# A change to a kernel

A Trainium2 kernel in raw Bass. Each change is traced through the code before it is run; then its result is given, and at the end why.

## The inputs

From the reference program:

~~~python
kernel_name = 'mk_seq_postln_d1_jaxref_r4_ed1e14'
~~~

The reference program's inputs, by name, type and shape:

~~~text
L0_attn_x: float32 [8, 512, 256]
L0_attn_Wqkv: float32 [256, 768]
L0_attn_Wout: float32 [256, 256]
L0_ffn_w1_w: float32 [1024, 256]
L0_ffn_w1_s: float32 [1024]
L0_ffn_w2_w: float32 [1024, 256]
L0_ffn_w2_s: float32 [1024]
L0_ffn_h1_w: float32 [1024, 1024]
L0_ffn_h1_s: float32 [1024]
L0_ffn_h2_w: float32 [1024, 1024]
L0_ffn_h2_s: float32 [1024]
L0_ffn_w3_w: float32 [256, 1024]
L0_ffn_w3_s: float32 [256]
~~~

## The kernel

This version passes the check below. Parts that the changes do not touch are left out, as marked.

~~~python
from contextlib import ExitStack
import numpy as np
import concourse.bass as bass
from concourse import mybir
ALU = mybir.AluOpType
ACT = mybir.ActivationFunctionType
AX = mybir.AxisListType
F32 = mybir.dt.float32
F32R = mybir.dt.float32r
U8 = mybir.dt.uint8
P = 128
NB = 8
TB = 512
NT = TB // P
D = 256
KD = D // P
H = 16
HD = D // H
HALF = HD // 2
HID = 1024
KH = HID // P
WINDOW = 128
EPS = 1e-5
MASKED = 3e38
GH = 4
NG = H // GH
STEPS = NG * NT
SLOT = 64
PARTS = 3 * HD
H8 = H // 2
NQK = 3
QK_A = (6 - 16, 13 - 16)
QK_B = (8 - 16, 14 - 16)
V_STEP = (3 - 16, 4 - 16)
HEAD_STEP = (7, 11, 15, 19)
PROJ_STEP = (21, 21)
TURN_STEP = (23, 23)
LOAD_X = 10
SPLIT_X = 17 - 32
QK_LOAD = (13 - 16, 13 - 16, 3, 4)
QK_STORES = 4 * 16
EARLY = (("P", 0), ("N", 0))
LAG_NORM, LAG_TURN, LAG_WEIGH = 2, 3, 4
NPROB = 3
FFN_AT = 24
STEP_PIECES = 3
UNITS = 24
GLU_UNITS = 16
SILU_STEP = {0: (0, 1), 1: (2, 3), 3: (4, 5), 4: (6, 7)}
GATE_EARLY = {1: (0,), 4: (4, 5), 5: (6,)}
GATE_LATE = {1: (1,), 2: (2, 3), 5: (7,)}
HIGH_STEP = {1: (0,), 2: (1,), 3: (2, 3), 4: (4, 5), 5: (6,), 6: (7,)}
H1_STEP = (8, 8, 10, 11, 12, 14, 15, 16)
H_FIRST = ((0, 0), (0, 1), (0, 2), (1, 0), (1, 1), (1, 2), (0, 3), (1, 3))
SLOTS = 12
NRING = 3
SLOT_COLS = 4 * 2 * P
SLOT_STEP = (-2, -1, 0, 2, 3, 4, 6, 8, 8, 10, 11, 12)
RAW_STEP = (3, 6, 9) + tuple(FFN_AT + (4 * j - 6) // 3 for j in range(NRING, SLOTS))
STEP_END = FFN_AT + 16 * NB + 1
WH2_STEP = (112, 114, 116, 118, 16 * NB + 1, 16 * NB + 2, 16 * NB + 3, 16 * NB + 5)
W3_STEP = 16 * NB + 6
W3_SPLIT = 16 * NB + 22
H1_LOAD = 16 * NB + 13
FIRST_ROPE = (1, 2)
HALVES = (slice(0, TB // 2), slice(TB // 2, TB))
WO_STEP = 6
def att_block(T, step):
    b, r = divmod(T - step, STEPS)
    return b if r == 0 and 0 <= b < NB else None
def ffn_block(T, step=0):
    return att_block(T, FFN_AT + step)
def misc_uses(T, early):
    uses = []
    for kind, steps in (("A", QK_A), ("B", QK_B), ("V", V_STEP), ("P", PROJ_STEP), ("N", TURN_STEP)):
        for n, step in enumerate(steps):
            b = att_block(T, step)
            if b is not None and (b > 0 or step >= 0) and ((kind, n) in EARLY) == early:
                uses.append((kind, b, n))
    return uses
def misc_order():
    order = []
    for T in range(FFN_AT + 16 * NB):
        order += misc_uses(T, True) + misc_uses(T, False)
    return order
MISC = misc_order()
MISC_NO = {use: n for n, use in enumerate(MISC)}
def glu_unit(m, up):
    return 4 * (m // 2) + 2 * up + m % 2
def unit_of(idx):
    if idx < GLU_UNITS:
        return ("U" if idx % 4 >= 2 else "G"), 2 * (idx // 4) + idx % 2
    return "H", idx - GLU_UNITS
def slot_units(j):
    return 4 * (j + 1) if j < 4 else GLU_UNITS + j - 3
def wait_count(eng, sem, count):
    if count > 0:
        eng.wait_ge(sem, count)
def build(nc, x, xT, wqkv, wout, wffn, wh2, w3, s1, s2, sh1, sh2, s3, cos, sin, lower, upper, bias, ident, out):
    x_v = x.rearrange("(b t p) d -> b p t d", b=NB, t=NT)
    out_v = out.rearrange("(b t p) d -> b p t d", b=NB, t=NT)
    with ExitStack() as ctx:
        def scratch(name, shape, dt=F32):
            return nc.dram_tensor(name, shape, dt, kind="Internal").ap()
        w_hi_d = scratch("w_hi_d", (SLOTS, P, SLOT_COLS))
        w_lo_d = scratch("w_lo_d", (SLOTS, P, SLOT_COLS))
        qk_d = scratch("qk_d", (2, 2 * H8, HALF, 3, 2, TB))
        x1_d = scratch("x1_d", (NB, P, NT, D))
        h1_d = scratch("h1_d", (NB, P, KH, TB))
        base = (nc.sbuf_base + 63) // 64 * 64
        cursor = [base]
        def sb(name, shape, dt=F32, at=None):
            size = int(np.prod(shape[1:])) * (1 if dt == U8 else 4)
            if at is None:
                at = cursor[0]
                cursor[0] += (size + 31) // 32 * 32
            return nc.alloc_sbuf_tensor_at(name, shape, dt, offset=at)
        def bank(name):
            return ctx.enter_context(nc.psum_tensor(name, [P, 512], F32))
        def sem(name):
            return ctx.enter_context(nc.semaphore(name))
        s1_s, s2_s, sh1_s, sh2_s = (sb(n, [P, KH]) for n in ("s1_s", "s2_s", "sh1_s", "sh2_s"))
        s3_s = sb("s3_s", [P, D])
        ident_s = sb("ident_s", [P, P])
        neg_half = sb("neg_half", [P, 4])
        s1_half, s12_half = sb("s1_half", [P, KH]), sb("s12_half", [P, KH])
        stats = sb("stats", [P, 4, 6])
        meanvar = sb("meanvar", [P, 4, 2])
        vareps, rstd0, rsq, rstd = (sb(n, [P, 4]) for n in ("vareps", "rstd0", "rsq", "rstd"))
        cstats = sb("cstats", [P, 4, 6])
        cmeanvar = sb("cmeanvar", [P, 4, 2])
        ring_at = cursor[0]
        ring_hi, ring_lo, ring_raw = [], [], []
        for i in range(NRING):
            ring_hi.append(sb(f"ring_hi{i}", [P, SLOT_COLS], F32R))
            ring_raw.append(sb(f"ring_raw{i}", [P, SLOT_COLS], at=cursor[0]))
            ring_lo.append(sb(f"ring_lo{i}", [P, SLOT_COLS], F32R))
        ring_end = cursor[0]
        bx_hi, bx_lo = sb("bx_hi", [P, KD, TB], F32R), sb("bx_lo", [P, KD, TB], F32R)
        zone_h0 = cursor[0]
        h0_hi, h0_lo = sb("h0_hi", [P, KH, TB], F32R), sb("h0_lo", [P, KH, TB], F32R)
        zone_h0_end = cursor[0]
        silu_s = [sb(f"silu_s{i}", [P, TB]) for i in range(2)]
        h0_s = [sb(f"h0_s{i}", [P, TB]) for i in range(2)]
        h1_s = [sb(f"h1_s{i}", [P, TB]) for i in range(2)]
        zone_q = cursor[0]
        wq_hi, wq_lo = sb("wq_hi", [P, KD, 3 * D], F32R), sb("wq_lo", [P, KD, 3 * D], F32R)
        cos_s, sin_s = sb("cos_s", [P, TB]), sb("sin_s", [P, TB])
        xT_hi = sb("xT_hi", [P, KD, TB], F32R)
        xT_raw = sb("xT_raw", [P, KD, TB], at=cursor[0])
        xT_lo = sb("xT_lo", [P, KD, TB], F32R)
        rope_p, rope_q = sb("rope_p", [P, 2, TB]), sb("rope_q", [P, 2, TB])
        qk_hi = sb("qk_hi", [P, 2, TB], F32R)
        zone_slots = cursor[0]
        qk_s = [sb(f"qk_s{i}", [P, 2, 2, TB], F32R) for i in range(NQK)]
        v_s = [sb(f"v_s{i}", [P, NT, H, HD, 2]) for i in range(2)]
        merged_s = [sb(f"merged_s{i}", [P, GH, P]) for i in range(2)]
        prob = [sb(f"prob{i}", [P, GH, P]) for i in range(NPROB)]
        probT = [sb(f"probT{j}", [P, GH, 2 * P]) for j in range(NT)]
        low = [sb(f"low{i}", [P, GH]) for i in range(2)]
        total = [sb(f"total{i}", [P, GH]) for i in range(2)]
        inv = [sb(f"inv{i}", [P, GH]) for i in range(2)]
        head_hi = [sb(f"head_hi{i}", [P, TB], F32R) for i in range(2)]
        head_lo = [sb(f"head_lo{i}", [P, TB], F32R) for i in range(2)]
        attT_hi, attT_lo = sb("attT_hi", [P, KD, TB], F32R), sb("attT_lo", [P, KD, TB], F32R)
        wo_hi, wo_lo = sb("wo_hi", [P, KD, D], F32R), sb("wo_lo", [P, KD, D], F32R)
        x_s = sb("x_s", [P, NT, D])
        bias_s = sb("bias_s", [P, P])
        take_s, lower_s, upper_s = (sb(n, [P, P], U8) for n in ("take_s", "lower_s", "upper_s"))
        a_end = cursor[0]
        assert a_end <= nc.sbuf_usable_end, a_end
        cursor[0] = zone_h0
        wq_f = sb("wq_f", [P, KD, 3 * D])
        wo_f = sb("wo_f", [P, KD, D])
        lower_f, upper_f = sb("lower_f", [P, P]), sb("upper_f", [P, P])
        assert cursor[0] <= zone_h0_end
        cursor[0] = zone_q
        wh2_hi, wh2_lo, wh2_raw = [], [], []
        for m in range(KH):
            wh2_hi.append(sb(f"wh2_hi{m}", [P, HID], F32R))
            wh2_raw.append(sb(f"wh2_raw{m}", [P, HID], at=cursor[0]))
            wh2_lo.append(sb(f"wh2_lo{m}", [P, HID], F32R))
            assert m != 3 or cursor[0] <= zone_slots
        w3_hi = sb("w3_hi", [P, KH, D], F32R)
        w3_raw = sb("w3_raw", [P, KH, D], at=cursor[0])
        w3_lo = sb("w3_lo", [P, KH, D], F32R)
        h1_hi, h1_lo = [None, None], [None, None]
        h1_hi[0], h1_lo[0] = sb("h1_hi0", [P, KH, TB], F32R), sb("h1_lo0", [P, KH, TB], F32R)
        h1_in = [sb(f"h1_in{i}", [P, TB]) for i in range(4)]
        assert cursor[0] <= a_end, (cursor[0], a_end)
        cursor[0] = zone_h0
        h1_hi[1], h1_lo[1] = sb("h1_hi1", [P, KH, TB], F32R), sb("h1_lo1", [P, KH, TB], F32R)
        assert cursor[0] <= zone_h0_end
        cursor[0] = ring_at
        h2_s = [sb(f"h2_s{i}", [P, TB]) for i in range(2)]
        h2_hi = [sb(f"h2_hi{i}", [P, TB], F32R) for i in range(2)]
        h2_lo = [sb(f"h2_lo{i}", [P, TB], F32R) for i in range(2)]
        x1_s = sb("x1_s", [P, NT, D])
        y_s = sb("y_s", [P, NT, D])
        assert cursor[0] <= ring_end
        banks = [bank(f"bank{i}") for i in range(8)]
        ps_ffn = banks[0:3]
        ps_score = banks[3:5]
        ps_probT, ps_head, ps_misc = banks[5], banks[6], banks[7]
        ps_first = {("A", 0): banks[0], ("B", 0): banks[1], ("A", 1): banks[2], ("B", 1): banks[6],
                    ("V", 0): banks[7], ("V", 1): banks[5]}
        ps_y = banks[3:5]
        N_CONST = 11
        const_in, const_set, zero_set = sem("const_in"), sem("const_set"), sem("zero_set")
        wattn_in = [sem("wq0_in"), sem("wq1_in"), sem("wo_in")]
        wattn_hi, wattn_split = sem("wattn_hi"), sem("wattn_split")
        xT_in, xT_hi_ready, xT_ready = sem("xT_in"), sem("xT_hi_ready"), sem("xT_ready")
        x_in = sem("x_in")
        first_done, misc_done = sem("first_done"), sem("misc_done")
        rope_read, rope_sum, qk_high, qk_low = sem("rope_read"), sem("rope_sum"), sem("qk_high"), sem("qk_low")
        qk_out = sem("qk_out")
        qk_in = [sem(f"qk_in{i}") for i in range(NQK)]
        v_ready = sem("v_ready")
        score_done, copied, merged, low_ready = sem("score_done"), sem("copied"), sem("merged"), sem("low_ready")
        exp_done, probT_done, mask_done = sem("exp_done"), sem("probT_done"), sem("mask_done")
        head_done, head_read = sem("head_done"), sem("head_read")
        inv_ready, prob_ready = sem("inv_ready"), sem("prob_ready")
        head_hi_ready, att_in = sem("head_hi_ready"), [sem("att_in0"), sem("att_in1")]
        res_read = sem("res_read")
        stats_ready, mean_ready, rstd_step, rstd_ready = (
            sem("stats_ready"), sem("mean_ready"), sem("rstd_step"), sem("rstd_ready"))
        x1_ready, x1_out = sem("x1_ready"), sem("x1_out")
        bx_hi_ready, bx_ready = sem("bx_hi_ready"), sem("bx_ready")
        w_in = [sem(f"w_in{i}") for i in range(NRING)]
        w_hi_ready, w_split = sem("w_hi_ready"), sem("w_split")
        w_out = [sem(f"w_out{i}") for i in range(NRING)]
        ffn_done, tanh_ready, silu_ready, gate_ready = (
            sem("ffn_done"), sem("tanh_ready"), sem("silu_ready"), sem("gate_ready"))
        h0_hi_ready, h0_split, h1_ready = sem("h0_hi_ready"), sem("h0_split"), sem("h1_ready")
        h1_out = [sem("h1_out0"), sem("h1_out1")]
        wh2_in = [sem(f"wh2_in{m}") for m in range(KH)]
        w3_in, w3_scaled = sem("w3_in"), sem("w3_scaled")
        wc_hi, wc_split = sem("wc_hi"), sem("wc_split")
        h1_in_s = [sem(f"h1_in_s{i}") for i in range(4)]
        gelu_ready, h1_hi_ready, h1_split = sem("gelu_ready"), sem("h1_hi_ready"), sem("h1_split")
        h2_mm, h2_ready, h2_hi_ready, h2_split = sem("h2_mm"), sem("h2_ready"), sem("h2_hi_ready"), sem("h2_split")
        w3_done, y_done, y_sum = sem("w3_done"), sem("y_done"), sem("y_sum")
        cstats_ready, cmean_ready, crstd_step, crstd_ready = (
            sem("cstats_ready"), sem("cmean_ready"), sem("crstd_step"), sem("crstd_ready"))
        x1_in, y_ready, y_out = sem("x1_in"), sem("y_ready"), [sem("y_out0"), sem("y_out1")]
        def w_count(b, j):
            return 16 * (j // NRING + 1) if b == 0 else 16 * 4 + 32 * ((SLOTS * (b - 1) + j) // NRING + 1)
        def qk_count(g):
            return 64 * (g // NQK + 1) + (20 * 16 if g % NQK == 0 else 0)
        def first_group_high(eng, r):
            for j in range(2):
                at = HALF * (r + 2 * j)
                lo = SLOT * r
                q, k = qk_hi[at:at + HALF].bitcast(F32), qk_hi[64 + at:64 + at + HALF].bitcast(F32)
                eng.dma_start(qk_s[0][lo:lo + 16, 0, j].bitcast(F32), q).then_inc(qk_in[0], 16)
                eng.dma_start(qk_s[0][lo + 16:lo + 32, 0, j].bitcast(F32), q).then_inc(qk_in[0], 16)
                eng.dma_start(qk_s[0][lo:lo + 16, 1, j].bitcast(F32), k).then_inc(qk_in[0], 16)
                eng.dma_start(qk_s[0][lo + 32:lo + 48, 1, j].bitcast(F32), k).then_inc(qk_in[0], 16)
        def first_group_low(eng, r):
            for j in range(2):
                at = HALF * (r + 2 * j)
                lo = SLOT * r
                eng.dma_start(qk_s[0][lo + 32:lo + 48, 0, j].bitcast(F32), rope_q[at:at + HALF]).then_inc(qk_in[0], 16)
                eng.dma_start(qk_s[0][lo + 16:lo + 32, 1, j].bitcast(F32),
                              rope_q[64 + at:64 + at + HALF]).then_inc(qk_in[0], 16)
        block = ctx.enter_context(nc.Block())
        @block.sync
        def _(sp):
# ... lines 269 to 276 left out
            def store_high(b, hf):
                n = 2 * b + hf
                sp.wait_ge(qk_high, n + 1)
                if b > 0:
                    for g in range(4 * (b - 1) + 2 * hf, 4 * (b - 1) + 2 * hf + 2):
                        sp.wait_ge(qk_in[g % NQK], qk_count(g))
                for rows, parts in ((slice(0, 64), slice(0, 2)), (slice(64, 128), slice(0, 3, 2))):
                    sp.dma_start(rows_d[hf][rows, parts],
                                 qk_hi[rows].bitcast(F32).unsqueeze(1).broadcast_to([64, 2, 2, TB])
                                 ).then_inc(qk_out, 16)
            def store_low(b, hf):
                sp.wait_ge(qk_low, 2 * b + hf + 1)
                sp.dma_start(rows_d[hf][0:64, 2], rope_q[0:64]).then_inc(qk_out, 16)
                sp.dma_start(rows_d[hf][64:128, 1], rope_q[64:128]).then_inc(qk_out, 16)
            def load_qk(b, hg):
                g, hf = 4 * b + hg, hg // 2
                sp.wait_ge(qk_out, QK_STORES * (2 * b + hf + 1))
                wait_count(sp, score_done, 8 * (g - 2))
                for qk in range(2):
                    for r in range(2):
                        h0 = qk * H8 + 4 * (hg % 2) + r
                        src = qk_d[hf, h0:h0 + 3:2].rearrange("j e s a t -> (e s a) j t")
                        sp.dma_start(qk_s[g % NQK][SLOT * r:SLOT * r + PARTS, qk].bitcast(F32),
                                     src).then_inc(qk_in[g % NQK], 16)
            def load_xT(b):
                sp.wait_ge(misc_done, MISC_NO["B", b - 1, 1] + 1)
                sp.dma_start(xT_raw[:], xT[b]).then_inc(xT_in, 16)
            def load_x(b):
                if b > 0:
                    sp.wait_ge(misc_done, MISC_NO["N", b - 1, 1] + 1)
                    sp.wait_ge(x1_out, 16 * b)
                sp.dma_start(x_s[:], x_v[b]).then_inc(x_in, 16)
            def store_x1(b):
                sp.wait_ge(x1_ready, 2 * b + 2)
                sp.dma_start(x1_d[b], x_s[:]).then_inc(x1_out, 16)
            def move_heads(b, hg):
                g = NG * b + hg
                sp.wait_ge(head_read, g + 1)
                if b > 0:
                    sp.wait_ge(misc_done, MISC_NO["P", b - 1, 1] + 1)
                rows = slice(64 * (hg % 2), 64 * (hg % 2) + 64)
                for dst, src in ((attT_hi, head_hi), (attT_lo, head_lo)):
                    sp.dma_start(dst[rows, hg // 2, :].bitcast(F32),
                                 src[g % 2][0:P:2, :].bitcast(F32)).then_inc(att_in[g % 2], 16)
            def load_weights(b, j):
                i = j % NRING
                wait_count(sp, ffn_done, UNITS * b + (slot_units(j - NRING) if j >= NRING else
                                                      slot_units(j + SLOTS - NRING) - UNITS))
                if b == 0:
                    wait_count(sp, w_out[i], 32 * (j // NRING))
                    sp.dma_start(ring_raw[i][:], wffn[j]).then_inc(w_in[i], 16)
                    return
                if b == 1:
                    sp.wait_ge(w_out[i], 32 * 4)
                sp.dma_start(ring_hi[i][:].bitcast(F32), w_hi_d[j]).then_inc(w_in[i], 16)
                sp.dma_start(ring_lo[i][:].bitcast(F32), w_lo_d[j]).then_inc(w_in[i], 16)
            def store_weights(j):
                i = j % NRING
                sp.wait_ge(w_split, j + 1)
                sp.dma_start(w_hi_d[j], ring_hi[i][:].bitcast(F32)).then_inc(w_out[i], 16)
                sp.dma_start(w_lo_d[j], ring_lo[i][:].bitcast(F32)).then_inc(w_out[i], 16)
            def store_h1(b, m):
                sp.wait_ge(h1_ready, KH * b + m + 1)
                sp.dma_start(h1_d[b, :, m, :], h1_s[m % 2][:]).then_inc(h1_out[m % 2], 16)
            def load_h1(b, k):
                wait_count(sp, h1_split, KH * b + k - 3)
                sp.dma_start(h1_in[k % 4][:], h1_d[b, :, k, :]).then_inc(h1_in_s[k % 4], 16)
# ... lines 344 to 354 left out
            def load_wh2(m):
                if m == 0:
                    sp.wait_ge(misc_done, MISC_NO["B", NB - 1, 1] + 1)
                    sp.wait_ge(rope_read, 4 * NB)
                if m == 3:
                    sp.wait_ge(qk_out, QK_STORES * 2 * NB)
                if m == 4:
                    sp.wait_ge(score_done, 2 * STEPS * NB)
                if m == 7:
                    sp.wait_ge(head_done, STEPS * NB)
                sp.dma_start(wh2_raw[m][:], wh2[m]).then_inc(wh2_in[m], 16)
            for T in range(STEP_END):
# ... lines 367 to 374 left out
                for hg in range(NG):
                    b = att_block(T, HEAD_STEP[hg])
                    if b is not None:
                        move_heads(b, hg)
# ... lines 379 to 382 left out
                for hf in range(2):
                    b = att_block(T, QK_B[hf] + 3)
                    if b is not None and b > 0:
                        store_high(b, hf)
                    b = att_block(T, QK_B[hf] + 4)
                    if b is not None and b > 0:
                        store_low(b, hf)
# ... lines 390 to 394 left out
                if b is not None and b >= 2:
                    load_xT(b)
                b = att_block(T, TURN_STEP[1])
                if b is not None:
                    store_x1(b)
# ... lines 400 to 415 left out
            def results_c(b):
                for pair in range(2):
                    t = slice(2 * pair, 2 * pair + 2)
                    sp.wait_ge(y_ready, 2 * b + pair + 1)
                    sp.dma_start(out_v[b][:, t], y_s[:, t]).then_inc(y_out[pair], 16)
# ... lines 421 to 436 left out
        def _(pe):
            def passes(w_h, w_l, a_h, a_l):
                return (w_h, a_h), (w_h, a_l), (w_l, a_h)
            def project_qk(acc, hf, second, kc):
                at = 2 * P * hf + P * second
                for n, (w, a) in enumerate(passes(wq_hi[:, kc, at:at + P], wq_lo[:, kc, at:at + P],
                                                  xT_hi[:, kc, :], xT_lo[:, kc, :])):
                    mm = pe.matmul(acc[:, :], w, a, start=(kc == 0 and n == 0), stop=(kc == KD - 1 and n == 2))
                return mm
            def project_v(acc, pair, kc):
                for u in range(2):
                    t = slice((2 * pair + u) * P, (2 * pair + u + 1) * P)
                    for n, (w, a) in enumerate(passes(wq_hi[:, kc, 2 * D:3 * D], wq_lo[:, kc, 2 * D:3 * D],
                                                      xT_hi[:, kc, t], xT_lo[:, kc, t])):
                        mm = pe.matmul(acc[:, u * D:(u + 1) * D], a, w, start=(kc == 0 and u == 0 and n == 0),
                                       stop=(kc == KD - 1 and n == 2), skip_group_check=True)
                return mm
            def project_out(pair):
                for u in range(2):
                    t = slice((2 * pair + u) * P, (2 * pair + u + 1) * P)
                    for kc in range(KD):
                        for n, (w, a) in enumerate(passes(wo_hi[:, kc, :], wo_lo[:, kc, :],
                                                          attT_hi[:, kc, t], attT_lo[:, kc, t])):
                            mm = pe.matmul(ps_misc[:, u * D:(u + 1) * D], a, w,
                                           start=(u == 0 and kc == 0 and n == 0),
                                           stop=(kc == KD - 1 and n == 2), skip_group_check=True)
                return mm
# ... lines 464 to 513 left out
            def prob_transpose(T):
                pe.wait_ge(prob_ready, T + 1)
                if T == 0:
                    pe.wait_ge(v_ready, 2)
                else:
                    pe.wait_ge(mask_done, T)
                for c in range(GH):
                    mm = pe.transpose(ps_probT[:, c * P:(c + 1) * P], prob[T % NPROB][:, c, :], ident_s[:, :])
                mm.then_inc(probT_done, 1)
# ... lines 523 to 536 left out
            def weigh_behind(T):
                b, s = divmod(T, STEPS)
                i = s % NT
                if i == 0:
                    return
                pe.wait_ge(mask_done, T + 1)
                weigh(b, s // NT, i - 1)
                if i == NT - 1:
                    weigh(b, s // NT, i)
            def bank_free(b, idx):
                if idx < 3 and b == 0:
                    pe.wait_ge(rope_read, 4)
                    return
                if idx < 3:
                    pe.wait_ge(h1_ready, KH * (b - 1) + 5 + idx + 1)
                    return
                kind, m = unit_of(idx - 3)
                read = {"G": silu_ready, "U": gate_ready, "H": h1_ready}[kind]
                pe.wait_ge(read, KH * b + m + 1)
            def ring_ready(b, j):
                if b == 0:
                    pe.wait_ge(w_split, j + 1)
                else:
                    pe.wait_ge(w_in[j % NRING], w_count(b, j))
# ... lines 561 to 589 left out
            def warm(a, w, count):
                for _ in range(count):
                    pe.matmul(ps_ffn[2][:, :], a, w, start=True, stop=True)
# ... lines 593 to 612 left out
            for T in range(STEP_END):
                if T < STEPS * NB:
                    scores(T)
                if LAG_WEIGH <= T < STEPS * NB + LAG_WEIGH:
                    weigh_behind(T - LAG_WEIGH)
                if LAG_TURN <= T < STEPS * NB + LAG_TURN:
                    prob_transpose(T - LAG_TURN)
                for use in misc_uses(T, True):
                    misc(*use)
                if T == FIRST_ROPE[1]:
                    pe.wait_ge(rope_read, 3)
                b, f = divmod(T - FFN_AT, STEPS)
                if 0 <= b < NB:
                    for q in range(STEP_PIECES * f, STEP_PIECES * f + STEP_PIECES):
# ... lines 627 to 646 left out
            def second(b, m, acc, tok):
                for k in range(KH):
                    if m == 0:
                        pe.wait_ge(h1_split, KH * b + k + 1)
                    for n, (w, a) in enumerate(passes(wh2_hi[m][:, k * P:(k + 1) * P], wh2_lo[m][:, k * P:(k + 1) * P],
                                                      h1_hi[b % 2][:, k, tok], h1_lo[b % 2][:, k, tok])):
                        mm = pe.matmul(acc[:, tok], w, a, start=(k == 0 and n == 0), stop=(k == KH - 1 and n == 2))
                mm.then_inc(h2_mm, 1)
# ... lines 655 to 677 left out
        def _(act):
            def stage_v(b, pair, src):
                wait_count(act, head_done, STEPS * (b - 1))
                dst = v_s[b % 2][:, 2 * pair:2 * pair + 2].rearrange("p t h d x -> p (t h d) x")
                act.activation(dst[:, :, 0], src[:, :], ACT.Copy).then_inc(v_ready, 1)
            def qk_top(b, hf):
                n = 2 * b + hf
                act.wait_ge(rope_sum, n + 1)
                wait_count(act, qk_out, QK_STORES * n)
                act.activation(qk_hi[:], rope_p[:], ACT.Copy).then_inc(qk_high, 1)
            def copy_scores(T):
                for r in range(2):
                    act.wait_ge(score_done, 2 * T + r + 1)
                    wait_count(act, exp_done, T - 1)
                    act.activation(merged_s[T % 2][:, r::2, :],
                                   ps_score[r][:, :].rearrange("p (h n) -> p h n", h=2)[:, :, P:2 * P],
                                   ACT.Copy).then_inc(copied, 1)
            def exponentials(T):
                act.wait_ge(low_ready, T + 1)
                wait_count(act, probT_done, T - NPROB + 1)
                wait_count(act, inv_ready, T - 1)
                for c in range(GH):
                    a = act.activation(prob[T % NPROB][:, c, :], merged_s[T % 2][:, c, :], ACT.Exp,
                                       bias=low[T % 2][:, c:c + 1], scale=-1.0,
                                       accum_out=total[T % 2][:, c:c + 1])
                a.then_inc(exp_done, 1)
            def head_top(b, hg):
                g = NG * b + hg
                act.wait_ge(head_done, NT * (g + 1))
                wait_count(act, att_in[g % 2], 32 * (g // 2))
                act.activation(head_hi[g % 2][:, :], ps_head[:, :], ACT.Copy).then_inc(head_hi_ready, 1)
            def bx_top(b, kc):
                act.wait_ge(misc_done, MISC_NO["N", b, kc] + 1)
                wait_count(act, ffn_done, UNITS * (b - 1) + GLU_UNITS)
                act.activation(bx_hi[:, kc, :], ps_misc[:, :], ACT.Copy).then_inc(bx_hi_ready, 1)
            def gate_tanh(b, m):
                act.wait_ge(ffn_done, UNITS * b + glu_unit(m, 0) + 1)
                wait_count(act, gate_ready, KH * b + m - 1)
                act.activation(silu_s[m % 2][:], ps_ffn[glu_unit(m, 0) % 3][:, :], ACT.Tanh,
                               scale=s1_half[:, m:m + 1]).then_inc(tanh_ready, 1)
            def h0_top(b, m):
                act.wait_ge(gate_ready, KH * b + m + 1)
                wait_count(act, ffn_done, UNITS * b)
                act.activation(h0_hi[:, m, :], h0_s[m % 2][:], ACT.Copy).then_inc(h0_hi_ready, 1)
            def h1_copy(b, m):
                idx = GLU_UNITS + m
                act.wait_ge(ffn_done, UNITS * b + idx + 1)
                wait_count(act, h1_out[m % 2], 16 * (KH // 2 * b + m // 2))
                act.activation(h1_s[m % 2][:], ps_ffn[idx % 3][:, :], ACT.Copy).then_inc(h1_ready, 1)
            def weight_top(j):
                act.wait_ge(w_in[j % NRING], w_count(0, j))
                act.activation(ring_hi[j % NRING][:], ring_raw[j % NRING][:], ACT.Copy).then_inc(w_hi_ready, 1)
            def split_h1(b, k):
                act.wait_ge(h1_in_s[k % 4], 16 * (KH // 4 * b + k // 4 + 1))
                act.activation(h1_in[k % 4][:], h1_in[k % 4][:], ACT.Gelu,
                               scale=sh1_s[:, k:k + 1]).then_inc(gelu_ready, 1)
                act.wait_ge(gelu_ready, KH * b + k + 1)
                wait_count(act, h2_mm, KH * (b - 1))
                if b == 1:
                    act.wait_ge(ffn_done, UNITS * NB)
                act.activation(h1_hi[b % 2][:, k, :], h1_in[k % 4][:], ACT.Copy).then_inc(h1_hi_ready, 1)
# ... lines 739 to 753 left out
            for T in range(STEP_END):
                f = (T - FFN_AT) % STEPS
                b = ffn_block(T, f)
                a = att_block(T, TURN_STEP[1] + 1)
                if a is not None:
                    bx_top(a, 1)
                if T < STEPS * NB and T % NT:
                    copy_scores(T)
                for n in range(2):
                    a = att_block(T, V_STEP[n] + 1)
                    if a is not None and a > 0:
                        act.wait_ge(misc_done, MISC_NO["V", a, n] + 1)
# ... lines 766 to 768 left out
                for m in HIGH_STEP.get(f, ()):
                    if b is not None:
                        h0_top(b, m)
                a = att_block(T, TURN_STEP[0])
                if a is not None:
                    bx_top(a, 0)
                for hg in range(NG):
                    a = att_block(T, HEAD_STEP[hg])
                    if a is not None:
                        head_top(a, hg)
# ... lines 779 to 782 left out
                for hf in range(2):
                    a = att_block(T, QK_B[hf] + 2)
                    if a is not None and a > 0:
                        qk_top(a, hf)
# ... lines 787 to 826 left out
        def _(dve):
            def rope_first(b, hf, src):
                n = 2 * b + hf
                wait_count(dve, qk_low, n)
                wait_count(dve, qk_out, QK_STORES * n)
                dve.tensor_tensor(rope_p[:, 0, :], src[:, :], cos_s[:], ALU.mult)
                dve.tensor_tensor(rope_q[:, 1, :], src[:, :], sin_s[:], ALU.mult).then_inc(rope_read, 1)
            def rope_second(src):
                dve.tensor_tensor(rope_q[:, 0, :], src[:, :], sin_s[:], ALU.mult)
                dve.tensor_tensor(rope_p[:, 1, :], src[:, :], cos_s[:], ALU.mult).then_inc(rope_read, 1)
# ... lines 837 to 853 left out
            def masks(T):
                b, s = divmod(T, STEPS)
                g, i = T // NT, s % NT
                turned = ps_probT[:, :].rearrange("p (c n) -> p c n", c=GH)
                dve.wait_ge(probT_done, T + 1)
                wait_count(dve, head_done, NT * (g - 1) + i + 1)
                dve.nop(nofuse=True)
                op = dve.copy_predicated(probT[i][:, :, 0:P], lower_s[:].unsqueeze(1).broadcast_to([P, GH, P]), turned)
                if i > 0:
                    op = dve.copy_predicated(probT[i - 1][:, :, P:2 * P],
                                             upper_s[:].unsqueeze(1).broadcast_to([P, GH, P]), turned)
                op.then_inc(mask_done, 1)
            def inverse(T):
                dve.wait_ge(exp_done, T + 1)
                wait_count(dve, prob_ready, T - 1)
                dve.reciprocal(inv[T % 2][:], total[T % 2][:]).then_inc(inv_ready, 1)
            def head_low(b, hg):
                g = NG * b + hg
                dve.wait_ge(head_hi_ready, g + 1)
                dve.tensor_tensor(head_lo[g % 2][:, :], ps_head[:, :], head_hi[g % 2][:, :].bitcast(F32),
                                  ALU.subtract).then_inc(head_read, 1)
            def residual(b, pair):
                dve.wait_ge(misc_done, MISC_NO["P", b, pair] + 1)
                if pair == 0:
                    dve.wait_ge(x_in, 16 * (b + 1))
                r = x_s[:, 2 * pair:2 * pair + 2, :]
                dve.tensor_tensor(r, ps_misc[:, :].rearrange("p (t d) -> p t d", t=2), r,
                                  ALU.add).then_inc(res_read, 1)
                dve.wait_ge(res_read, 2 * b + pair + 1)
                statistics(x_s, stats, meanvar, pair, b, stats_ready, mean_ready)
            def statistics(src, raw, mv, pair, b, stats_sem, mean_sem):
                for u in range(2):
                    dve.bn_stats(raw[:, 2 * pair + u, :], src[:, 2 * pair + u, :]).then_inc(stats_sem, 1)
                dve.wait_ge(stats_sem, 2 * (2 * b + pair) + 2)
                dve.nop(nofuse=True)
                for u in range(2):
                    dve.bn_aggr(mv[:, 2 * pair + u, :], raw[:, 2 * pair + u, :]).then_inc(mean_sem, 1)
            def normed(src, mv, pair, b, rstd_sem, ready):
                dve.wait_ge(rstd_sem, 2 * b + pair + 1)
                for u in range(2):
                    t = 2 * pair + u
                    op = dve.tensor_scalar(src[:, t, :], src[:, t, :], mv[:, t, 0:1], rstd[:, t:t + 1],
                                           ALU.subtract, ALU.mult)
                op.then_inc(ready, 1)
            def bx_low(b, kc):
                dve.wait_ge(bx_hi_ready, KD * b + kc + 1)
                dve.tensor_tensor(bx_lo[:, kc, :], ps_misc[:, :], bx_hi[:, kc, :].bitcast(F32),
                                  ALU.subtract).then_inc(bx_ready, 1)
            def swish(b, m):
                dve.wait_ge(tanh_ready, KH * b + m + 1)
                dve.scalar_tensor_tensor(silu_s[m % 2][:], silu_s[m % 2][:], 1.0,
                                         ps_ffn[glu_unit(m, 0) % 3][:, :], ALU.add, ALU.mult).then_inc(silu_ready, 1)
            def gating(b, m):
                dve.wait_ge(ffn_done, UNITS * b + glu_unit(m, 1) + 1)
                dve.wait_ge(silu_ready, KH * b + m + 1)
                wait_count(dve, h0_split, KH * b + m - 1)
                dve.scalar_tensor_tensor(h0_s[m % 2][:], ps_ffn[glu_unit(m, 1) % 3][:, :], s12_half[:, m:m + 1],
                                         silu_s[m % 2][:], ALU.mult, ALU.mult).then_inc(gate_ready, 1)
            def x_top(b):
                dve.wait_ge(xT_in, 16 * (b + 1))
                dve.tensor_copy(xT_hi[:], xT_raw[:]).then_inc(xT_hi_ready, 1)
            def split_h1(b, k):
                dve.wait_ge(h1_hi_ready, KH * b + k + 1)
                dve.tensor_tensor(h1_lo[b % 2][:, k, :], h1_in[k % 4][:], h1_hi[b % 2][:, k, :].bitcast(F32),
                                  ALU.subtract).then_inc(h1_split, 1)
# ... lines 919 to 945 left out
            for T in range(STEP_END):
                f = (T - FFN_AT) % STEPS
                b = ffn_block(T, f)
                if LAG_NORM <= T < STEPS * NB + LAG_NORM:
                    inverse(T - LAG_NORM)
                if b is not None:
                    for m in GATE_EARLY.get(f, ()):
                        gating(b, m)
                for hf in range(2):
                    a = att_block(T, QK_A[hf] + 1)
                    if a is not None and a > 0:
                        dve.wait_ge(misc_done, MISC_NO["A", a, hf] + 1)
                        rope_first(a, hf, ps_misc)
                    a = att_block(T, QK_B[hf] + 1)
                    if a is not None and a > 0:
                        dve.wait_ge(misc_done, MISC_NO["B", a, hf] + 1)
# ... lines 962 to 965 left out
                if T == FIRST_ROPE[1]:
                    dve.wait_ge(first_done, 4)
                    rope_second(ps_first["B", 1])
                a = att_block(T, PROJ_STEP[1] + 1)
                if a is not None:
                    residual(a, 1)
                a = att_block(T, TURN_STEP[1] + 1)
                if a is not None:
                    bx_low(a, 1)
                if T < STEPS * NB:
                    merge(T)
                if LAG_TURN <= T < STEPS * NB + LAG_TURN:
                    masks(T - LAG_TURN)
                a = att_block(T, PROJ_STEP[0])
                if a is not None:
                    residual(a, 0)
                a = att_block(T, PROJ_STEP[0] + 1)
                if a is not None:
                    normed(x_s, meanvar, 0, a, rstd_ready, x1_ready)
                a = att_block(T, TURN_STEP[0])
                if a is not None:
                    bx_low(a, 0)
                for hg in range(NG):
                    a = att_block(T, HEAD_STEP[hg])
                    if a is not None:
                        head_low(a, hg)
                if b is not None:
                    for m in GATE_LATE.get(f, ()):
                        gating(b, m)
                    for m in SILU_STEP.get(f, ()):
                        swish(b, m)
                a = att_block(T, PROJ_STEP[1] + 1)
                if a is not None:
                    normed(x_s, meanvar, 1, a, rstd_ready, x1_ready)
# ... lines 1000 to 1018 left out
            def out_rows(b, pair):
                dve.wait_ge(y_done, 2 * b + pair + 1)
                if pair == 0:
                    dve.wait_ge(x1_in, 16 * (b + 1))
                wait_count(dve, y_out[pair], 16 * b)
                dve.tensor_tensor(y_s[:, 2 * pair:2 * pair + 2, :], ps_y[pair][:, :].rearrange("p (t d) -> p t d", t=2),
                                  x1_s[:, 2 * pair:2 * pair + 2, :], ALU.add).then_inc(y_sum, 1)
                dve.wait_ge(y_sum, 2 * b + pair + 1)
                statistics(y_s, cstats, cmeanvar, pair, b, cstats_ready, cmean_ready)
# ... lines 1028 to 1048 left out
        def _(pool):
            def rotate(b, hf):
                n = 2 * b + hf
                pool.wait_ge(rope_read, 2 * n + 2)
                pool.tensor_tensor(rope_p[:, 0, :], rope_p[:, 0, :], rope_q[:, 0, :], ALU.subtract)
                pool.tensor_tensor(rope_p[:, 1, :], rope_p[:, 1, :], rope_q[:, 1, :], ALU.add).then_inc(rope_sum, 1)
            def qk_bottom(b, hf):
                n = 2 * b + hf
                pool.wait_ge(qk_high, n + 1)
                pool.wait_ge(rope_sum, n + 1)
                pool.tensor_tensor(rope_q[:].bitcast(F32R), rope_p[:], qk_hi[:].bitcast(F32),
                                   ALU.subtract).then_inc(qk_low, 1)
            def x_bottom(b):
                pool.wait_ge(xT_hi_ready, b + 1)
                pool.tensor_tensor(xT_lo[:], xT_raw[:], xT_hi[:].bitcast(F32), ALU.subtract).then_inc(xT_ready, 1)
            def h0_bottom(b, m):
                pool.wait_ge(h0_hi_ready, KH * b + m + 1)
                pool.tensor_tensor(h0_lo[:, m, :], h0_s[m % 2][:], h0_hi[:, m, :].bitcast(F32),
                                   ALU.subtract).then_inc(h0_split, 1)
            def weight_bottom(j):
                pool.wait_ge(w_hi_ready, j + 1)
                pool.tensor_tensor(ring_lo[j % NRING][:], ring_raw[j % NRING][:], ring_hi[j % NRING][:].bitcast(F32),
                                   ALU.subtract).then_inc(w_split, 1)
# ... lines 1072 to 1089 left out
            def normalise(T):
                pool.wait_ge(inv_ready, T + 1)
                p = prob[T % NPROB]
                pool.tensor_tensor(p[:], p[:], inv[T % 2][:].unsqueeze(2).broadcast_to([P, GH, P]),
                                   ALU.mult).then_inc(prob_ready, 1)
            def scale_w3():
                pool.wait_ge(w3_in, 16)
                pool.tensor_tensor(w3_raw[:], w3_raw[:], s3_s[:].unsqueeze(1).broadcast_to([P, KH, D]),
                                   ALU.mult).then_inc(w3_scaled, 1)
# ... lines 1099 to 1102 left out
            for T in range(STEP_END):
                f = (T - FFN_AT) % STEPS
                b = ffn_block(T, f)
                if LAG_NORM <= T < STEPS * NB + LAG_NORM:
                    normalise(T - LAG_NORM)
                for hf in range(2):
                    a = att_block(T, QK_B[hf] + 1)
                    if a is not None and a > 0:
                        rotate(a, hf)
                if T == FIRST_ROPE[1]:
                    rotate(0, 1)
                a = att_block(T, PROJ_STEP[0])
                if a is not None:
                    inverse_deviation(a, 0, meanvar, mean_ready, rstd_step, rstd_ready)
                a = att_block(T, PROJ_STEP[1] + 1)
                if a is not None:
                    inverse_deviation(a, 1, meanvar, mean_ready, rstd_step, rstd_ready)
# ... lines 1120 to 1122 left out
                for hf in range(2):
                    a = att_block(T, QK_B[hf] + 2)
                    if a is not None and a > 0:
                        qk_bottom(a, hf)
# ... lines 1127 to 1155 left out
def kernel(**inputs):
# ... lines 1157 to 1160 left out
    def chunks(w, k):
        return w.reshape(-1, P, k, P).transpose(0, 3, 2, 1)
    def pairs(w):
        return chunks(w, KD).reshape(KH // 2, 2, P, KD, P).transpose(0, 2, 1, 3, 4)
# ... lines 1165 to 1182 left out
    for name, array in arrays.items():
        array = np.ascontiguousarray(array)
        feed[f"in_{name}"] = array
        args[name] = nc.dram_tensor(f"in_{name}", array.shape, mybir.dt.from_np(array.dtype), kind="ExternalInput").ap()
    out = nc.dram_tensor("out_0", (NB * TB, D), F32, kind="ExternalOutput").ap()
# ... lines 1188 to 1191 left out
~~~

## The check

Each version is built for the chip and then run in the instruction-level simulator with its race detector on. The run must end, and the outputs must be finite and agree with the reference within bounds. A version can fail by a data race, a semaphore race, a deadlock, NaN or inf, wrong values, a read of memory that it has not written, or a refusal by the build. The simulator fills memory that was never written with NaN and refuses most reads of bytes that still belong to an earlier tile. The race detector takes semaphore waits and drains, with what follows from them, as order. Queue order serves between TensorE's matmuls and transposes, except in the row-tile case below; on another engine it does not order a compute instruction's write after an earlier compute instruction's read, whatever the distance. It also counts as data races, when nothing orders them, two engines on one PSUM bank and 32-partition quadrant, reads included; two matmuls from different row tiles of one tiling mode into one bank and quadrant; and two Pool instructions in which different Q7 cores both read or both write the same 16 partitions, the cores being counted from each operand's start partition. A wait on an engine's compute instruction covers its earlier compute instructions. Most reads of SBUF or PSUM bytes last written under another tensor's name are refused, padding included.

## Change 1, to the kernel above

~~~diff
--- before.py
+++ after.py
@@ -29,20 +29,20 @@
 PARTS = 3 * HD
 H8 = H // 2
 NQK = 3
-QK_A = (6 - 16, 13 - 16)
-QK_B = (8 - 16, 14 - 16)
-V_STEP = (3 - 16, 4 - 16)
-HEAD_STEP = (7, 11, 15, 19)
-PROJ_STEP = (21, 21)
-TURN_STEP = (23, 23)
+QK_A = (5 - 16, 13 - 16)
+QK_B = (7 - 16, 14 - 16)
+V_STEP = (2 - 16, 3 - 16)
+HEAD_STEP = (6, 10, 14, 18)
+PROJ_STEP = (20, 20)
+TURN_STEP = (22, 22)
 LOAD_X = 10
 SPLIT_X = 17 - 32
 QK_LOAD = (13 - 16, 13 - 16, 3, 4)
 QK_STORES = 4 * 16
 EARLY = (("P", 0), ("N", 0))
-LAG_NORM, LAG_TURN, LAG_WEIGH = 2, 3, 4
+LAG_NORM, LAG_TURN, LAG_WEIGH = 2, 2, 3
 NPROB = 3
-FFN_AT = 24
+FFN_AT = 23
 STEP_PIECES = 3
 UNITS = 24
 GLU_UNITS = 16
~~~

### Trace

1. The diff, in order.
- QK_A[0] 6→5 and QK_B[0] 8→7 (minus 16); the second entries stay. V_STEP 3,4→2,3. These touch bank 7 (ps_misc), xT_hi/lo, rope_p/q and v_s.
- HEAD_STEP, PROJ_STEP and TURN_STEP each drop by one: ps_head, head_hi/lo, attT, x_s, bx.
- LAG_TURN 3→2 and LAG_WEIGH 4→3: ps_probT, probT, ps_head, mask_done, head_done.
- FFN_AT 24→23: FFN steps, RAW_STEP from j=3, STEP_END 153→152, and MISC's range 152→151.
LOAD_X, SPLIT_X, QK_LOAD, WH2_STEP, W3_STEP, W3_SPLIT and H1_LOAD keep absolute values.

2. Transpose lag. At PE iteration T, `prob_transpose(T - 2)` waits `prob_ready` T-1. That is Pool's normalise(T-2), first in Pool iteration T. It waits inv_ready from inverse(T-2), first in DVE iteration T, which waits exp_done T-1 from exponentials(T-2). `exponentials(T)` waits `inv_ready, T - 1`, i.e. inverse(T-2), and never a later one. Is there a loop? The transpose also waits mask_done T-2, from masks(T-3), now in DVE iteration T-1. Every arrow points to an earlier iteration or an earlier place in the same one. T=2: prob_ready 1, v_ready 2. T=60: prob_ready 59, mask_done 58. T=129: prob_ready 128, mask_done 127. No cycle in the printed waits.

3. prob ring. exponentials(T) overwrites prob[T%3] after `probT_done, T - NPROB + 1` = T-2, so transpose(T-3) is complete; PE now issues it at iteration T-1. The count is independent of lag, so the reuse is ordered.

4. masks(T-2) at DVE iteration T waits probT_done T-1, from PE iteration T, placed before misc and FFN pieces. It also waits head_done 4(g-1)+i+1. For masks(4g+3), iteration 4g+5, that is 4g: weigh_behind(4g-1), PE iteration 4g+2. For masks(4g), iteration 4g+2, head_done 4g-3 comes from weigh_behind(4g-3) at PE iteration 4g. Both are earlier.

5. weigh_behind(T-3) waits mask_done T-2, masks(T-3) from DVE iteration T-1, the same distance as before. Group g ends at PE iteration 4g+6, and HEAD_STEP[0]=6, spacing 4, matches. The next group first writes bank 6 at iteration 4g+8, against head_low in DVE iteration 4g+6. The wait inside weigh is left out; the printed schedule leaves it able to be met.

6. Startup, bank 6. ps_first["B",1] is bank 6, read by `rope_second(ps_first["B", 1])` at DVE T=2. The first weigh is weigh_behind(1) at PE T=4, formerly 5. Can it write while rope_second reads? It waits mask_done 2, from masks(1) in DVE iteration 3, after rope_second; even masks(0) follows rope_second within iteration 2. A wait on a DVE instruction covers earlier ones, so bank 6 is ordered.

7. Startup, banks 5 and 7. transpose(0) writes bank 5 (first V1) at T=2, after `pe.wait_ge(v_ready, 2)`. MISC's first use is V(1,0), now T=2 instead of 3. Bank 7 held first V0, whose reader raises v_ready. V is in the late group, after prob_transpose(0) in the same PE iteration, so the v_ready 2 wait precedes it, exactly where both moved together. Moving only V_STEP would have lost this, by the printed lines.

8. V(1,0) at T=2 reads xT_hi/lo of block 1. SPLIT_X for b=1 gives T=1. The split call sites and misc's wait are left out; by the constants the split still precedes V by one iteration instead of two. For b=2: load_xT waits B(1,1), T=14; split T=17; V T=18. x_top and x_bottom need only xT_in and each other, so the smaller margin adds no dependence on V.

9. Bank 7 sequence mod 16 was V3 V4 P5 A6 N7 B8 A13 B14 and is now V2 V3 P4 A5 N6 B7 A13 B14. The order is unchanged, and MISC_NO is rebuilt from the same function on all engines. Consumers are relative: A0 read at 6, ahead of bx_low; N1 read at 7 before B0's result is read at 8. P1 (late, T=20) against residual(a,0), DVE iteration 20 after masks(18): the transposition comes earlier in PE 20, so masks can finish. misc_free is left out, but it works by use rather than by T as far as its users show.

10. Rope reuse. rope_first(b,0) at DVE 16b-10 waits qk_out 64·2b, last stored at sync iteration 16b-14. rope_first(b,1) at 16b-2 waits stores of (b,0), now at sync 16b-6 and 16b-5. Loads at 16b-3 follow them. load_qk(4b+1) waits score_done 8(4b-1), reached at PE 16b-5. These all close by issue earlier than need.

11. V staging: head_done 16(b-1) is reached at PE 16b-14; stage_v at ACT 16b-13 waits it. Both moved by one. x: store_x1(b-1) at sync 16b+6 precedes load_x(b) at 16b+10, with x1_out waited.

12. FFN. N at 22, bx_top(·,1) and FFN start at 23: same distances. A1 now meets f=6 rather than 5, so rope_first(·,1) sits at f=7. Gatings f=5 are then already issued; PE pieces at f=6 need earlier gatings and h0 splits. SLOT_STEP and RAW_STEP (25 for j=3, 35 for j=11) stay relative to FFN_AT, and load_weights is guarded by ffn_done and w_out.

13. Tail. The last FFN iteration is 23+127=150; H1_STEP 16 of block 7 is 23+112+16=151, below STEP_END 152. W3_SPLIT=150 and H1_LOAD=141 still fall in the loop. Does a call at W3_SPLIT+2=152 exist? It would be skipped and could hang, but that line is left out and nothing printed shows it. wh2 m=4 at 129 waits score_done 256 (PE 127); m=7 at 133 waits head_done 128 (PE 131). Weighing ends earlier, so the m=7 overlay has more room.

14. Weighing. No printed buffer loses its wait, and no printed cycle appears. The riskiest new access is PE's T=4 write to bank 6 after the first rope read, closed by `pe.wait_ge(mask_done, T + 1)`; next is V(1,0) in bank 7, behind v_ready 2. The remaining doubt is a left-out fixed step near 152. A pass is forecast.

Verdict before the run: it passes the check (chance of passing: 80 in 100).

### Result

The version passed the check. It also gave the right result on a Trainium2 chip.

## Why change 1 passed

A near version deadlocked:

~~~text
DeadlockException: Deadlock detected!
simulate(): machine quiescent with 13 timeline(s) still parked — deadlock:
  Core 0: PE waits for DVE, DVE waits for PE.
  Core 0: PE is stuck at I-1470 (EventSemaphore, just before kernel.py:532): mask_done (Sem129) is 1 and must be >= 2. DVE I-12789 (CopyPredicated, kernel.py:863) would add 1, but comes 2 instructions after I-12787, where DVE is stuck; 126 more instructions would add to it.
[cut]
~~~

From that version to this one:

~~~diff
--- before.py
+++ after.py
@@ -41,5 +41,5 @@
 QK_STORES = 4 * 16
 EARLY = (("P", 0), ("N", 0))
-LAG_NORM, LAG_TURN, LAG_WEIGH = 2, 3, 3
+LAG_NORM, LAG_TURN, LAG_WEIGH = 2, 2, 3
 NPROB = 3
 FFN_AT = 23
~~~

The change moves both attention lags: transposes run two steps behind the scores and weighing three. The easiest place to break is PE's loop, where `weigh_behind(T - LAG_WEIGH)` is issued before `prob_transpose(T - LAG_TURN)`. `weigh_behind` waits `mask_done` for its own step. `masks` on DVE raises that only after `dve.wait_ge(probT_done, T + 1)`, which PE's transpose of the same step feeds. The rule comes from the code: LAG_WEIGH must exceed LAG_TURN.

With 2 and 3, transpose(1) is issued at PE T=3 and masks(1) in DVE iteration 3. weigh_behind(1) is at PE T=4, so its wait for 2 can be met.

The near version had 3 and 3. weigh_behind(0) returned at once because i is 0. At T=4, weigh_behind(1) waited for `mask_done` 2 ahead of transpose(1) in the same PE iteration, while masks(1) waited for `probT_done` 2. The message shows this: `mask_done` "is 1 and must be >= 2", and DVE is stuck two instructions before the CopyPredicated that would add 1. Line 863 is the second `copy_predicated` of masks(1). The first one lies between, so DVE is stuck at the nop, where the `probT_done` wait holds it: for masks(1) the `head_done` count is negative and adds no wait. The only differing line is `LAG_NORM, LAG_TURN, LAG_WEIGH = 2, 2, 3`.

The shorter transpose lag is affordable because Pool's `normalise(T - LAG_NORM)` waits on nothing from that PE iteration.

The trace in hindsight. The forecast was right. Step 5 decided it, placing `mask_done` T-2 in DVE iteration T-1, one iteration ahead of the weighing; step 2 showed that the transpose at lag 2 closes no cycle. The final weighing named bank 6 as the main risk, although the lag gap was the tighter one.

Step 13 is false in "head_done 128 (PE 131)": weigh_behind(127) is at PE 130, still before the load at 133.

Step 7's "Moving only V_STEP would have lost this" is a guess, since misc_free is left out. Steps 5, 8 and 9 also leaned on left-out parts of weigh, the split calls and misc_free. The pass settles their doubts for this version, and step 13's about a call at 152.

To carry over. When the lags of a software pipeline change, compare the issue order of its stages within one loop iteration on an in-order engine. A stage issued first that waits, through another engine, on the same step of a stage issued later needs a lag larger by at least one.
